# A change to a kernel

A Trainium2 kernel in Tile for eight cores. Each change is traced through the code before it is run; then its result is given, and at the end why.

## The inputs

From the reference program:

~~~python
kernel_name = 'mk_prb_d1_jaxref_r4_402321'
~~~

The reference program's inputs, by name, type and shape, before any split over the cores:

~~~text
L0_attn_x: bfloat16 [2, 4096, 256]
L0_attn_W_el: bfloat16 [256, 24]
L0_attn_b_el: bfloat16 [24]
L0_attn_W_le: bfloat16 [24, 256]
L0_attn_b_le: bfloat16 [256]
L0_ffn_w1: bfloat16 [256, 1024]
L0_ffn_b1: bfloat16 [1024]
L0_ffn_w2: bfloat16 [1024, 256]
L0_ffn_b2: bfloat16 [256]
~~~

## The kernel

This version passes the check below.

~~~python
import math
import ml_dtypes
import numpy as np
import concourse.bass as bass
import concourse.tile as tile
from concourse import mybir
from concourse.libnrt import (
    PhysicalAddress,
    get_dma_mask_from_physical,
    logical_to_physical_core_id,
)
N_CORES = 8
D_MODEL = 256
D_HID = 1024
N_TOK = 8192
TOK = N_TOK // N_CORES
P = 128
NT = TOK // P
NQ = 4
TQ = NT // NQ
NG = NT // 4
QTOK = TQ * P
NB = 24
HB = D_HID // P
CW = D_MODEL + NB
N_WARM = 10
PE = mybir.EngineType.PE
ACT = mybir.EngineType.Activation
DVE = mybir.EngineType.DVE
BF = mybir.dt.bfloat16
F32 = mybir.dt.float32
ALU = mybir.AluOpType
ACTF = mybir.ActivationFunctionType
AX = mybir.AxisListType
POOL = mybir.EngineType.Pool
SP = mybir.EngineType.SP
GOLAY_A = np.array(
    [
        [1, 1, 1, 0, 1, 1, 1, 0, 0, 0, 1, 1],
        [1, 1, 0, 1, 1, 1, 0, 0, 0, 1, 1, 0],
        [1, 0, 1, 1, 1, 0, 0, 0, 1, 1, 0, 1],
        [0, 1, 1, 1, 0, 0, 0, 1, 1, 0, 1, 1],
        [0, 0, 0, 0, 1, 1, 1, 1, 1, 1, 1, 1],
        [1, 1, 1, 1, 0, 0, 0, 0, 0, 0, 0, 0],
        [0, 0, 0, 0, 1, 1, 1, 1, 0, 0, 0, 0],
        [1, 1, 0, 0, 1, 1, 0, 0, 1, 1, 0, 0],
        [1, 0, 1, 0, 1, 0, 1, 0, 1, 0, 1, 0],
        [0, 1, 0, 1, 0, 1, 0, 1, 0, 1, 0, 1],
        [1, 0, 0, 1, 1, 0, 0, 1, 1, 0, 0, 1],
        [0, 1, 1, 0, 0, 1, 1, 0, 0, 1, 1, 0],
    ],
    dtype=np.float32,
)
def input_shard_spec():
    return {}
def _bf16_consts():
    n = np.arange(D_MODEL)
    ang = 2.0 * np.pi * np.outer(n, n) / D_MODEL
    hart = (np.cos(ang) + np.sin(ang)) / 16.0
    hart = hart.reshape(2, P, D_MODEL).transpose(1, 0, 2)
    return np.ascontiguousarray(hart).astype(ml_dtypes.bfloat16)
def _small_consts():
    hmat = np.concatenate([GOLAY_A.T, np.eye(12, dtype=np.float32)], axis=1)
    chk = np.zeros((P, 48), np.float32)
    for t in range(4):
        chk[32 * t : 32 * t + NB, 12 * t : 12 * t + 12] = hmat.T
    packed = np.ascontiguousarray(np.concatenate([np.eye(P), chk], axis=1).astype(ml_dtypes.bfloat16))
    packed = packed.view(np.float32)
    p = np.arange(P)
    e = p[:, None] * 8 + np.arange(8)[None, :]
    sc = np.array([2.0, 4.0, 8.0, 16.0, 32.0])
    inside = e[:, None, :] < (sc * sc)[None, :, None]
    limit = np.where(inside, 0.0, -3.0e38)
    lx = np.log(sc)
    den = 5.0 * np.sum(lx * lx) - np.sum(lx) ** 2
    coef = -(5.0 * lx - np.sum(lx)) / den
    val = e + 1.0
    table = coef[None, :, None] * np.log(val)[:, None, :]
    k = np.stack([p, p + P], axis=1)
    ka = np.abs(np.where(k < 128, k, k - 256)) / 256.0 + 1e-08
    base = np.concatenate([np.pi - ka, np.pi / 2 + ka], axis=1)
    slope = np.concatenate([-1.0 - 0.5 * ka, -1.0 - 0.1 * ka * ka], axis=1)
    quad = np.full((P, 4), -0.2)
    parts = [limit.reshape(P, 40), val, table.reshape(P, 40), base, slope, quad]
    return np.concatenate([packed] + [a.astype(np.float32) for a in parts], axis=1)
def kernel(tc: tile.TileContext, ins: dict, outs: list) -> None:
    nc = tc.nc
    out = outs[0]
    x = ins["L0_attn_x"][:, :, :].rearrange("b s d -> (b s) d")
    hart_d = nc.inline_tensor(_bf16_consts(), name="hart_c")
    cf_np = _small_consts()
    cf_d = nc.inline_tensor(cf_np, name="cf")
    CF = cf_np.shape[1]
    with (
        tc.sbuf_pool(name="sb", bufs=1) as sb,
        tc.psum_pool(name="ps_t", bufs=1) as ps_t,
        tc.psum_pool(name="ps_h", bufs=4) as ps_h,
        tc.psum_pool(name="ps_o", bufs=2) as ps_o,
        tc.psum_pool(name="ps_m", bufs=1) as ps_m,
    ):
        xs = sb.tile([P, 8], BF, name="xs")
        cf = sb.tile([P, CF], F32, name="cf_s")
        xt = [sb.tile([P, n, D_MODEL], BF, name=f"x{i}") for i, n in enumerate((1, 1, TQ, NT - 2 * TQ))]
        def xtile(t):
            return xt[t][:, 0, :] if t < 2 else xt[2][:, t - 2, :] if t < 4 else xt[3][:, t - 4, :]
        def xtiles(a, b):
            return xt[2][:, a - 2 : b - 2, :] if a < 4 else xt[3][:, a - 4 : b - 4, :]
        w1 = [sb.tile([P, 2, D_HID // 2], BF, name=f"w1{i}") for i in range(2)]
        w2 = sb.tile([P, HB, D_MODEL], BF, name="w2")
        hx = sb.tile([P, 2, D_MODEL], BF, name="hx")
        wel = sb.tile([P, 2, NB], BF, name="wel")
        b1r = sb.tile([HB, P], BF, name="b1r")
        belb = sb.tile([P, NB], BF, name="belb")
        w4 = sb.tile([P, 4, D_MODEL], BF, name="w4")
        w1v = ins["L0_ffn_w1"][:, :].rearrange("(c p) h -> p c h", p=P)
        nc.scalar.dma_start(out=xs[:], in_=x[0:4, :].rearrange("r (p e) -> (r p) e", e=8))
        hh = D_HID // 2
        for arm in tc.SwitchCoreId([SP], n=256):
            rank = arm.logical % N_CORES
            xm = x[rank * TOK : (rank + 1) * TOK, :].rearrange("(p t) d -> p t d", t=NT)
            for t in range(TQ):
                nc.sync.dma_start(out=xt[t][:], in_=xm[:, t : t + 1, :])
            nc.sync.dma_start(out=cf[:], in_=cf_d[:, :])
            nc.sync.dma_start(out=xt[2][:], in_=xm[:, TQ : 2 * TQ, :])
            nc.sync.dma_start(out=w1[0][:], in_=w1v[:, :, 0:hh])
            nc.sync.dma_start(out=w1[1][:], in_=w1v[:, :, hh:])
            nc.sync.dma_start(out=xt[3][:], in_=xm[:, 2 * TQ :, :])
        nc.sync.dma_start(out=hx[:], in_=hart_d[:, :, :])
        nc.sync.dma_start(out=w2[:], in_=ins["L0_ffn_w2"][:, :].rearrange("(c p) d -> p c d", p=P))
        nc.sync.dma_start(
            out=belb[:], in_=ins["L0_attn_b_el"][:].rearrange("(o n) -> o n", o=1).broadcast_to([P, NB])
        )
        warm = sb.tile([P, 256], BF, name="warm")
        nc.vector.memset(warm[:], 0.0)
        rowavg = sb.tile([P, P], BF, name="rowavg")
        nc.vector.memset(rowavg[:], 0.0)
        blkavg = sb.tile([P, 4], BF, name="blkavg")
        nc.vector.memset(blkavg[:], 0.0)
        for r in range(4):
            nc.vector.memset(rowavg[32 * r : 32 * r + 32, 32 * r : 32 * r + 32], 1.0 / D_MODEL)
        for b, n in enumerate((1, 2, 8, 32)):
            nc.vector.memset(blkavg[0:n, b : b + 1], 0.25 ** (b + 1))
        ones_b = sb.tile([P, P], BF, name="ones_b")
        nc.vector.memset(ones_b[:], 1.0)
        ones = sb.tile([P, P], F32, name="ones")
        nc.vector.memset(ones[:], 1.0)
        neg_half = sb.tile([P, 4], F32, name="neg_half")
        nc.vector.memset(neg_half[:], -0.5)
        eps = sb.tile([P, 1], F32, name="eps")
        nc.vector.memset(eps[:], 1e-05)
        junk = sb.tile([P, 3], F32, name="junk")
        nc.vector.memset(w4[:].rearrange("p t d -> p (t d)"), 0.0)
        bits = [sb.tile([P, 4, 32], BF, name=f"bits{g}") for g in range(NG)]
        for g in range(NG):
            nc.vector.memset(bits[g][:], 1.0)
        nc.gpsimd.dma_start(out=b1r[:], in_=ins["L0_ffn_b1"][:].rearrange("(c p) -> c p", p=P))
        nc.gpsimd.dma_start(out=wel[:], in_=ins["L0_attn_W_el"][:, :].rearrange("(c p) n -> p c n", p=P))
        for t in range(4):
            nc.sync.dma_start(out=w4[32 * t : 32 * t + NB, t, :], in_=ins["L0_attn_W_le"][:, :])
        for i, b in enumerate(("L0_attn_b_le", "L0_ffn_b2")):
            nc.sync.dma_start(
                out=w4[NB + i : NB + i + 1, :, :],
                in_=ins[b][:].rearrange("(o u d) -> o u d", o=1, u=1).broadcast_to([1, 4, D_MODEL]),
            )
        o = 0
        def cut(n):
            nonlocal o
            o += n
            return cf[:, o - n : o]
        packed = cut(P // 2 + 24).bitcast(BF)
        ident, chk = packed[:, 0:P], packed[:, P : P + 48]
        limit = cut(40).rearrange("p (b e) -> p b e", b=5)
        val = cut(8)
        table = cut(40)
        base, slope, quad = cut(4), cut(4), cut(4)
        pw = ps_o.tile([P, 512], F32, name="po")
        def warm_up(n):
            for _ in range(n):
                nc.tensor.matmul(pw[:, 0:256], lhsT=warm[:, 0:P], rhs=warm[:], start=True, stop=True)
        xnT = [sb.tile([P, 2, n * P], BF, name=f"xnT{q}") for q, n in enumerate((TQ, TQ, 2 * TQ))]
        mv = [sb.tile([P, 2], F32, name=f"mv{t}") for t in range(2)] + [None] * (NT - 2)
        rstd = [sb.tile([P, 1], F32, name=f"rstd{t}") for t in range(2)] + [None] * (NT - 2)
        mv4 = sb.tile([P, 4, 2], F32, name="mv4")
        rstd4 = sb.tile([P, 4], F32, name="rstd4")
        xn = [sb.tile([P, D_MODEL], BF, name=f"xn{t}") for t in range(NT)]
        mv2 = sb.tile([P, 2, 2], F32, name="mv2b")
        rstd2 = sb.tile([P, 2], F32, name="rstd2b")
        for t in range(2, NT):
            m, r, o = (mv2, rstd2, t - 2) if t < 4 else (mv4, rstd4, t - 4)
            mv[t], rstd[t] = m[:, o, :], r[:, o : o + 1]
        bst = [sb.tile([P, 6], F32, name=f"bst{t}") for t in range(NT)]
        def stats(t):
            nc.vector.bn_stats(out=bst[t][:], in_=xtile(t))
        def aggr(t):
            nc.vector.bn_aggr(out=mv[t][:], in_=bst[t][:])
        def root_act(t):
            nc.scalar.activation(
                out=rstd[t][:], in_=mv[t][:, 1:2], func=ACTF.Abs_reciprocal_sqrt, bias=eps[:], scale=1.0
            )
        def root_pool(r, v, n):
            nc.gpsimd.tensor_scalar(out=r, in0=v, scalar1=1e-05, scalar2=None, op0=ALU.add)
            nc.gpsimd.tensor_tensor(out=r, in0=r, in1=neg_half[:, 0:n], op=ALU.pow)
        def root_eps(t):
            nc.vector.tensor_scalar(out=rstd[t], in0=mv[t][:, 1:2], scalar1=1e-05, scalar2=None, op0=ALU.add)
            nc.gpsimd.tensor_tensor(out=rstd[t], in0=rstd[t], in1=neg_half[:, 0:1], op=ALU.pow)
        def norm(t):
            nc.vector.tensor_scalar(
                out=xn[t][:],
                in0=xtile(t),
                scalar1=mv[t][:, 0:1],
                scalar2=rstd[t][:],
                op0=ALU.subtract,
                op1=ALU.mult,
            )
        def new_pt():
            pt = ps_t.tile([P, 1024], BF, name="pt")
            return pt, pt[:, 0 : 2 * QTOK].rearrange("p (c t) -> p c t", c=2)
        def turn(t, ptv):
            tt = t % TQ
            for c in range(2):
                nc.tensor.transpose(ptv[:, c, tt * P : (tt + 1) * P], xn[t][:, c * P : (c + 1) * P], ident)
        pm = ps_m.tile([P, 512], F32, name="pm")
        mean = sb.tile([P, 5], F32, name="mean")
        xl = sb.tile([P, 5, 8], F32, name="xl")
        above = sb.tile([P, 5, 8], BF, name="above")
        hit = sb.tile([P, 5, 8], F32, name="hit")
        hsum = sb.tile([P, 1], F32, name="hsum")
        dd = sb.tile([P, 1], F32, name="dd")
        arg = sb.tile([P, 4], F32, name="arg")
        sn = sb.tile([P, 4], F32, name="sn")
        g = sb.tile([P, 2], F32, name="g")
        def dim_sums():
            pv = pm[:, 0:40].rearrange("p (b e) -> p b e", b=5)
            for b in range(5):
                lhsT = rowavg[:] if b == 4 else blkavg[:, b : b + 1].broadcast_to([P, P])
                n = 4 if b == 0 else 8
                nc.tensor.matmul(pv[:, b, 0:n], lhsT=lhsT, rhs=xs[:, 0:n], start=True, stop=True)
        def dim_means():
            pv = pm[:, 0:40].rearrange("p (b e) -> p b e", b=5)
            nc.vector.tensor_reduce(out=mean[:, 0:1], in_=pv[:, 0, 0:4], axis=AX.X, op=ALU.add)
            nc.vector.tensor_reduce(out=mean[:, 1:5], in_=pv[:, 1:5, :], axis=AX.X, op=ALU.add)
        def dim_mask():
            nc.gpsimd.tensor_tensor(out=xl[:], in0=xs[:].unsqueeze(1).broadcast_to([P, 5, 8]), in1=limit, op=ALU.add)
        def dim_above():
            nc.vector.tensor_tensor(
                out=above[:], in0=xl[:], in1=mean[:].unsqueeze(2).broadcast_to([P, 5, 8]), op=ALU.is_gt
            )
        def dim_count():
            for e in range(8):
                nc.tensor.matmul(pm[:, 40:45], lhsT=ones_b[:], rhs=above[:, :, e], start=e == 0, stop=e == 7)
        def dim_hit():
            nc.vector.tensor_tensor(
                out=hit[:],
                in0=val.unsqueeze(1).broadcast_to([P, 5, 8]),
                in1=pm[:, 40:45].unsqueeze(2).broadcast_to([P, 5, 8]),
                op=ALU.is_equal,
            )
        def dim_fit():
            hf = hit[:].rearrange("p b e -> p (b e)")
            nc.vector.scalar_tensor_tensor(
                out=hf, in0=hf, scalar=1.0, in1=table, op0=ALU.mult, op1=ALU.mult, accum_out=hsum[:]
            )
            nc.tensor.matmul(pm[:, 45:46], lhsT=ones[:], rhs=hsum[:], start=True, stop=True)
        def dim_clip():
            nc.vector.tensor_scalar(out=dd[:], in0=pm[:, 45:46], scalar1=1.0, scalar2=2.0, op0=ALU.max, op1=ALU.min)
        def horner(c0, c1):
            nc.vector.scalar_tensor_tensor(out=arg[:], in0=c0, scalar=dd[:], in1=c1, op0=ALU.mult, op1=ALU.add)
        hTs = [sb.tile([P, HB, n * P], BF, name=f"hT{q}") for q, n in enumerate((TQ, TQ, 2 * TQ))]
        def place(t):
            q = min(t // TQ, 2)
            return q, slice((t - q * TQ) * P, (t - q * TQ + 1) * P)
        def w1_of(hb, c):
            hh = HB // 2
            return w1[hb // hh][:, c, (hb % hh) * P : (hb % hh + 1) * P]
        def mm1_mul(ph, q, hh, ts):
            for i in range(2):
                for c in range(2):
                    nc.tensor.matmul(
                        ph[:, i, ts], lhsT=w1_of(2 * hh + i, c), rhs=xnT[q][:, c, ts], start=c == 0, stop=c == 1
                    )
        def mm1_act(ph, q, hh):
            for i in range(2):
                hb = 2 * hh + i
                nc.scalar.activation(
                    out=hTs[q][:, hb, :], in_=ph[:, i, :], func=ACTF.Gelu, bias=b1t[:, hb : hb + 1], scale=1.0
                )
        def mm1(q, hh):
            ph = ps_h.tile([P, 2, QTOK], F32, name="ph")
            mm1_mul(ph, q, hh, slice(0, QTOK))
            mm1_act(ph, q, hh)
        def mm1_wide(hb):
            ph = ps_h.tile([P, 2, QTOK], F32, name="ph")
            phf = ph[:].rearrange("p a t -> p (a t)")
            for c in range(2):
                nc.tensor.matmul(phf, lhsT=w1_of(hb, c), rhs=xnT[2][:, c, :], start=c == 0, stop=c == 1)
            nc.scalar.activation(
                out=hTs[2][:, hb, :], in_=phf, func=ACTF.Gelu, bias=b1t[:, hb : hb + 1], scale=1.0
            )
        b1t = sb.tile([P, HB], F32, name="b1t")
        nbel = sb.tile([P, NB], F32, name="nbel")
        hg = sb.tile([P, 2, D_MODEL], BF, name="hg")
        hwg = sb.tile([P, 2, NB], BF, name="hwg")
        cm = sb.tile([P, 2, D_MODEL], BF, name="cm")
        lm = sb.tile([P, 2, NB], BF, name="lm")
        cT = [sb.tile([P, P], BF, name=f"cT{g}") for g in range(NG)]
        def golay(gi):
            b = bits[gi]
            bf = b[:].rearrange("p t n -> p (t n)")
            pl = ps_m.tile([P, 512], F32, name="pm")
            plv = pl[:, 0 : 4 * 32].rearrange("p (t n) -> p t n", n=32)
            for t in range(4):
                q, ts = place(4 * gi + t)
                for c in range(2):
                    nc.tensor.matmul(
                        plv[:, t, 0:NB],
                        lhsT=xnT[q][:, c, ts],
                        rhs=lm[:, c, :],
                        start=c == 0,
                        stop=c == 1,
                    )
            nc.vector.tensor_tensor(
                out=b[:, :, 0:NB],
                in0=plv[:, :, 0:NB],
                in1=nbel[:].unsqueeze(1).broadcast_to([P, 4, NB]),
                op=ALU.is_gt,
            )
            yield
            bT = sb.tile([P, P], BF, name=f"bT{gi}")
            pt = ps_m.tile([P, 512], F32, name="pm")[:, 0 : P // 2].bitcast(BF)
            nc.tensor.transpose(pt, bf, ident)
            nc.vector.tensor_copy(out=bT[:], in_=pt)
            yield
            pk = ps_m.tile([P, 512], F32, name="pm")
            nc.tensor.matmul(pk[:, 0:48], lhsT=bT[:], rhs=chk, start=True, stop=True)
            syn = sb.tile([P, 4, 12], BF, name=f"syn{gi}")
            nc.vector.tensor_scalar(
                out=syn[:].rearrange("p t n -> p (t n)"), in0=pk[:, 0:48], scalar1=0.5, scalar2=None, op0=ALU.is_gt
            )
            wt = sb.tile([P, 4], F32, name=f"wt{gi}")
            yield
            nc.vector.tensor_reduce(out=wt[:], in_=syn[:], axis=AX.X, op=ALU.add)
            yield
            nc.vector.scalar_tensor_tensor(
                out=syn[:],
                in0=wt[:].unsqueeze(2).broadcast_to([P, 4, 12]),
                scalar=3.5,
                in1=syn[:],
                op0=ALU.is_le,
                op1=ALU.mult,
            )
            yield
            nc.vector.tensor_tensor(out=b[:, :, 0:12], in0=b[:, :, 0:12], in1=syn[:], op=ALU.not_equal)
            yield
            pt = ps_m.tile([P, 512], F32, name="pm")[:, 0 : P // 2].bitcast(BF)
            nc.tensor.transpose(pt, bf, ident)
            nc.vector.tensor_copy(out=cT[gi][:], in_=pt)
            yield
        def mm2_hb(t, dst, hb, start):
            q, ts = place(t)
            nc.tensor.matmul(dst, lhsT=hTs[q][:, hb, ts], rhs=w2[:, hb, :], start=start, stop=False)
        def mm2_lin(t, dst):
            q, ts = place(t)
            for c in range(2):
                nc.tensor.matmul(dst, lhsT=xnT[q][:, c, ts], rhs=cm[:, c, :], start=False, stop=False)
        def mm2_end(t, dst, stop=True):
            nc.tensor.matmul(dst, lhsT=cT[t // 4][:], rhs=w4[:, t % 4, :], start=False, stop=stop)
        chunks = [(0, 2)] + [(t, t + 1) for t in range(2, NT)]
        osb = [sb.tile([P, b - a, D_MODEL], BF, name=f"o{a}") for a, b in chunks]
        otile = [osb[k][:, t - a, :] for k, (a, b) in enumerate(chunks) for t in range(a, b)]
        def new_po():
            return ps_o.tile([P, TQ, D_MODEL], F32, name="po")
        def add_x(t, po):
            nc.vector.tensor_tensor(out=otile[t], in0=po[:, t % TQ, :], in1=xtile(t), op=ALU.add)
        def mm2(t):
            po = new_po()
            for hb in range(HB):
                mm2_hb(t, po[:, t % TQ, :], hb, hb == 0)
            mm2_lin(t, po[:, t % TQ, :])
            mm2_end(t, po[:, t % TQ, :])
            add_x(t, po)
        t0, t1 = slice(0, P), slice(P, 2 * P)
        with tc.manual_schedule(engines={PE, ACT, DVE, POOL}):
            nc.scalar.activation(out=junk[:, 0:1], in_=eps[:], func=ACTF.Abs_reciprocal_sqrt)
            warm_up(N_WARM)
            dim_sums()
            warm_up(6)
            stats(0)
            aggr(0)
            root_act(0)
            dim_means()
            stats(1)
            dim_mask()
            norm(0)
            aggr(1)
            root_act(1)
            dim_above()
            pt0, ptv0 = new_pt()
            turn(0, ptv0)
            nc.scalar.copy(out=xnT[0][:, :, t0], in_=ptv0[:, :, t0])
            nc.scalar.activation(out=junk[:, 1:2], in_=eps[:], func=ACTF.Sin)
            dim_count()
            warm_up(1)
            stats(2)
            norm(1)
            turn(1, ptv0)
            dim_hit()
            aggr(2)
            root_pool(rstd[2], mv[2][:, 1:2], 1)
            phs0 = [ps_h.tile([P, 2, QTOK], F32, name="ph") for hh in range(HB // 2)]
            mm1_mul(phs0[0], 0, 0, t0)
            dim_fit()
            ptb = pm[:, 256 : 256 + HB // 2].bitcast(BF)
            nc.tensor.transpose(ptb, b1r[:], ident[0:HB, 0:HB])
            mm1_mul(phs0[1], 0, 1, t0)
            stats(3)
            nc.vector.tensor_copy(out=xnT[0][:, :, t1], in_=ptv0[:, :, t1])
            dim_clip()
            aggr(3)
            horner(quad, slope)
            root_eps(3)
            horner(arg[:], base)
            nc.scalar.activation(out=sn[:], in_=arg[:], func=ACTF.Sin, scale=1.0)
            nc.scalar.activation(out=junk[:, 2:3], in_=eps[:], func=ACTF.Gelu)
            nc.gpsimd.tensor_tensor(out=g[:], in0=sn[:, 0:2], in1=sn[:, 2:4], op=ALU.mult)
            nc.vector.tensor_copy(out=b1t[:], in_=ptb)
            norm(2)
            norm(3)
            for hh in range(2):
                mm1_mul(phs0[hh], 0, hh, t1)
                mm1_act(phs0[hh], 0, hh)
            mm1_mul(phs0[2], 0, 2, slice(0, QTOK))
            mm1_act(phs0[2], 0, 2)
            pt1, ptv1 = new_pt()
            turn(2, ptv1)
            mm1_mul(phs0[3], 0, 3, slice(0, QTOK))
            mm1_act(phs0[3], 0, 3)
            hwp = pm[:, 64 : 64 + 2 * NB].rearrange("p (c n) -> p c n", c=2)
            for kb in range(2):
                for jb in range(2):
                    nc.tensor.matmul(
                        hwp[:, kb, :],
                        lhsT=hx[:, jb, kb * P : (kb + 1) * P],
                        rhs=wel[:, jb, :],
                        start=jb == 0,
                        stop=jb == 1,
                    )
            nc.vector.tensor_copy(out=xnT[1][:, :, t0], in_=ptv1[:, :, t0])
            turn(3, ptv1)
            for kb in range(2):
                nc.vector.tensor_scalar(
                    out=hg[:, kb, :], in0=hx[:, kb, :], scalar1=g[:, kb : kb + 1], scalar2=None, op0=ALU.mult
                )
            nc.vector.tensor_copy(out=xnT[1][:, :, t1], in_=ptv1[:, :, t1])
            nc.vector.tensor_tensor(
                out=hwg[:], in0=hwp, in1=g[:].unsqueeze(2).broadcast_to([P, 2, NB]), op=ALU.mult
            )
            def filtered(dst, src):
                for jb in range(2):
                    for kb in range(2):
                        nc.tensor.matmul(
                            dst[:, jb, :],
                            lhsT=hx[:, kb, jb * P : (jb + 1) * P],
                            rhs=src[:, kb, :],
                            start=kb == 0,
                            stop=kb == 1,
                        )
            ph4 = new_po()
            mm1_mul(ph4, 1, 0, t0)
            mm1_mul(ph4, 1, 0, t1)
            mm1_act(ph4, 1, 0)
            pc = new_pt()[0][:].bitcast(F32).rearrange("p (c d) -> p c d", c=2)
            filtered(pc, hg)
            lmp = pm[:, 128 : 128 + 2 * NB].rearrange("p (c n) -> p c n", c=2)
            filtered(lmp, hwg)
            nc.gpsimd.tensor_scalar(out=nbel[:], in0=belb[:], scalar1=-1.0, scalar2=None, op0=ALU.mult)
            stats(4)
            stats(5)
            aggr(4)
            aggr(5)
            nc.vector.tensor_copy(out=lm[:], in_=lmp)
            root_pool(rstd4[:, 0:2], mv4[:, 0:2, 1], 2)
            nc.vector.tensor_copy(out=cm[:, 0, :], in_=pc[:, 0, :])
            nc.vector.tensor_copy(out=cm[:, 1, :], in_=pc[:, 1, :])
            mm1(1, 1)
            g0 = golay(0)
            next(g0)
            po = new_po()
            def mm2_both(hb):
                for t in range(2):
                    mm2_hb(t, po[:, t, :], hb, hb == 0 and t == 0)
            mm2_both(0)
            stats(6)
            stats(7)
            aggr(6)
            aggr(7)
            root_pool(rstd4[:, 2:4], mv4[:, 2:4, 1], 2)
            mm1(1, 2)
            next(g0)
            norm(4)
            mm2_both(1)
            mm2_both(2)
            next(g0)
            next(g0)
            norm(5)
            mm1(1, 3)
            next(g0)
            mm2_both(3)
            next(g0)
            norm(6)
            norm(7)
            mm2_both(4)
            mm2_both(5)
            pt2, ptv2 = new_pt()
            turn(4, ptv2)
            turn(5, ptv2)
            nc.vector.tensor_copy(out=xnT[2][:, :, 0:QTOK], in_=ptv2)
            next(g0)
            mm2_both(6)
            mm2_both(7)
            for t in range(2):
                mm2_lin(t, po[:, t, :])
            pt3, ptv3 = new_pt()
            turn(6, ptv3)
            turn(7, ptv3)
            nc.vector.tensor_copy(out=xnT[2][:, :, QTOK:], in_=ptv3)
            for t in range(2):
                mm2_end(t, po[:, t, :], stop=t == 1)
            for t in range(2):
                add_x(t, po)
            po2 = new_po()
            dst2 = po2[:, 0, :]
            for hb in range(4):
                mm2_hb(2, dst2, hb, hb == 0)
            mm1_wide(0)
            mm1_wide(1)
            g1 = golay(1)
            next(g1)
            for hb in range(4, HB):
                mm2_hb(2, dst2, hb, False)
            next(g1)
            mm1_wide(2)
            next(g1)
            mm2_lin(2, dst2)
            mm2_end(2, dst2)
            next(g1)
            next(g1)
            next(g1)
            add_x(2, po2)
            mm1_wide(3)
            mm1_wide(4)
            next(g1)
            mm2(3)
            for hb in range(5, HB):
                mm1_wide(hb)
            for t in range(4, NT):
                mm2(t)
        groups = [[(1, 8)]] * 3 + [[(1, 4), (4, 8)]] * 4
        parts = [(k, lo, hi) for k in range(len(chunks)) for lo, hi in groups[k]]
        recv = [
            sb.tile([P, hi - lo, chunks[k][1] - chunks[k][0], D_MODEL], BF, name=f"recv{k}_{lo}") for k, lo, hi in parts
        ]
        outv = out[:, :, :].rearrange("b s d -> (b s) d").rearrange("(r p t) d -> p r t d", r=N_CORES, p=P)
        with tc.collective(
            replica_groups=[list(range(N_CORES))], shared_outs=[r[:] for r in recv], sems=len(parts)
        ) as cc:
            for arm in tc.SwitchCoreId([POOL, SP], n=256):
                rank = arm.logical % N_CORES
                phys0 = logical_to_physical_core_id(arm.logical - rank, arm.node_id_4, trn_type="TRN2")
                pa0 = PhysicalAddress.from_phys(phys0, node_id=arm.node_id_4)
                if rank == 0:
                    cc.wait_entry_barrier(synchronizes=[r[:] for r in recv])
                    for i, (k, lo, hi) in enumerate(parts):
                        a, b = chunks[k]
                        if lo == 1:
                            nc.sync.dma_start(out=outv[:, 0, a:b, :], in_=osb[k][:])
                        n_in = 0
                        for r in range(lo, hi):
                            ps = logical_to_physical_core_id(arm.logical - rank + r, arm.node_id_4, trn_type="TRN2")
                            n_in += bin(get_dma_mask_from_physical(ps, phys0)).count("1")
                        cc.wait_inc(cc.sems[i], n_in, acquire=[recv[i][:]])
                        nc.sync.dma_start(out=outv[:, lo:hi, a:b, :], in_=recv[i][:])
                else:
                    mask = get_dma_mask_from_physical(arm.pa.phys, phys0)
                    for i, (k, lo, hi) in enumerate(parts):
                        if lo <= rank < hi:
                            cc.remote_dma(
                                recv[i][:, rank - lo, :, :],
                                osb[k][:],
                                remote_sem=cc.sems[i],
                                pid=pa0.pnc,
                                routing_id=pa0.rid,
                                dma_engine_mask=mask,
                            )
~~~

## The check

Each version is built for the chip and then run in the instruction-level simulator with its race detector on. The run must end, and the outputs must be finite and agree with the reference within bounds. A version can fail by a data race, a semaphore race, a deadlock, NaN or inf, wrong values, a read of memory that it has not written, or a refusal by the build. The simulator fills memory that was never written with NaN and refuses most reads of bytes that still belong to an earlier tile. Tile gives a tile its slot at its first write; tiles of one tag take their slots in the order in which the code first writes them, while other ready work may be reordered; a deadlock over slots is found when the kernel is built.

## Change 1, to the kernel above

~~~diff
--- before.py
+++ after.py
@@ -111,7 +111,7 @@
         wel = sb.tile([P, 2, NB], BF, name="wel")
         b1r = sb.tile([HB, P], BF, name="b1r")
         belb = sb.tile([P, NB], BF, name="belb")
-        w4 = sb.tile([P, 4, D_MODEL], BF, name="w4")
+        w4 = sb.tile([P, D_MODEL], BF, name="w4")
         w1v = ins["L0_ffn_w1"][:, :].rearrange("(c p) h -> p c h", p=P)
         nc.scalar.dma_start(out=xs[:], in_=x[0:4, :].rearrange("r (p e) -> (r p) e", e=8))
         hh = D_HID // 2
@@ -149,18 +149,17 @@
         eps = sb.tile([P, 1], F32, name="eps")
         nc.vector.memset(eps[:], 1e-05)
         junk = sb.tile([P, 3], F32, name="junk")
-        nc.vector.memset(w4[:].rearrange("p t d -> p (t d)"), 0.0)
+        nc.vector.memset(w4[:], 0.0)
         bits = [sb.tile([P, 4, 32], BF, name=f"bits{g}") for g in range(NG)]
         for g in range(NG):
             nc.vector.memset(bits[g][:], 1.0)
         nc.gpsimd.dma_start(out=b1r[:], in_=ins["L0_ffn_b1"][:].rearrange("(c p) -> c p", p=P))
         nc.gpsimd.dma_start(out=wel[:], in_=ins["L0_attn_W_el"][:, :].rearrange("(c p) n -> p c n", p=P))
         for t in range(4):
-            nc.sync.dma_start(out=w4[32 * t : 32 * t + NB, t, :], in_=ins["L0_attn_W_le"][:, :])
+            nc.sync.dma_start(out=w4[32 * t : 32 * t + NB, :], in_=ins["L0_attn_W_le"][:, :])
         for i, b in enumerate(("L0_attn_b_le", "L0_ffn_b2")):
             nc.sync.dma_start(
-                out=w4[NB + i : NB + i + 1, :, :],
-                in_=ins[b][:].rearrange("(o u d) -> o u d", o=1, u=1).broadcast_to([1, 4, D_MODEL]),
+                out=w4[NB + i : P : 32, :], in_=ins[b][:].rearrange("(o d) -> o d", o=1).broadcast_to([4, D_MODEL])
             )
         o = 0
         def cut(n):
@@ -355,15 +354,16 @@
             nc.tensor.transpose(pt, bf, ident)
             nc.vector.tensor_copy(out=cT[gi][:], in_=pt)
             yield
-        def mm2_hb(t, dst, hb, start):
+        def mm2_hb(t, dst, hb, start, stop=False):
             q, ts = place(t)
-            nc.tensor.matmul(dst, lhsT=hTs[q][:, hb, ts], rhs=w2[:, hb, :], start=start, stop=False)
+            nc.tensor.matmul(dst, lhsT=hTs[q][:, hb, ts], rhs=w2[:, hb, :], start=start, stop=stop)
         def mm2_lin(t, dst):
             q, ts = place(t)
             for c in range(2):
                 nc.tensor.matmul(dst, lhsT=xnT[q][:, c, ts], rhs=cm[:, c, :], start=False, stop=False)
-        def mm2_end(t, dst, stop=True):
-            nc.tensor.matmul(dst, lhsT=cT[t // 4][:], rhs=w4[:, t % 4, :], start=False, stop=stop)
+        def mm2_fix(t, dst, start, stop):
+            r = slice(32 * (t % 4), 32 * (t % 4) + 32)
+            nc.tensor.matmul(dst, lhsT=cT[t // 4][r, :], rhs=w4[r, :], start=start, stop=stop)
         chunks = [(0, 2)] + [(t, t + 1) for t in range(2, NT)]
         osb = [sb.tile([P, b - a, D_MODEL], BF, name=f"o{a}") for a, b in chunks]
         otile = [osb[k][:, t - a, :] for k, (a, b) in enumerate(chunks) for t in range(a, b)]
@@ -371,12 +371,11 @@
             return ps_o.tile([P, TQ, D_MODEL], F32, name="po")
         def add_x(t, po):
             nc.vector.tensor_tensor(out=otile[t], in0=po[:, t % TQ, :], in1=xtile(t), op=ALU.add)
-        def mm2(t):
-            po = new_po()
+        def mm2_rest(t, po):
+            dst = po[:, t % TQ, :]
+            mm2_lin(t, dst)
             for hb in range(HB):
-                mm2_hb(t, po[:, t % TQ, :], hb, hb == 0)
-            mm2_lin(t, po[:, t % TQ, :])
-            mm2_end(t, po[:, t % TQ, :])
+                mm2_hb(t, dst, hb, False, hb == HB - 1)
             add_x(t, po)
         t0, t1 = slice(0, P), slice(P, 2 * P)
         with tc.manual_schedule(engines={PE, ACT, DVE, POOL}):
@@ -466,94 +465,100 @@
                         )
             ph4 = new_po()
             mm1_mul(ph4, 1, 0, t0)
-            mm1_mul(ph4, 1, 0, t1)
-            mm1_act(ph4, 1, 0)
-            pc = new_pt()[0][:].bitcast(F32).rearrange("p (c d) -> p c d", c=2)
+            pc = new_po()
             filtered(pc, hg)
             lmp = pm[:, 128 : 128 + 2 * NB].rearrange("p (c n) -> p c n", c=2)
             filtered(lmp, hwg)
+            mm1_mul(ph4, 1, 0, t1)
+            mm1_act(ph4, 1, 0)
             nc.gpsimd.tensor_scalar(out=nbel[:], in0=belb[:], scalar1=-1.0, scalar2=None, op0=ALU.mult)
             stats(4)
+            nc.vector.tensor_copy(out=lm[:], in_=lmp)
+            nc.vector.tensor_copy(out=cm[:, 0, :], in_=pc[:, 0, :])
+            nc.vector.tensor_copy(out=cm[:, 1, :], in_=pc[:, 1, :])
             stats(5)
+            mm1(1, 1)
+            g0 = golay(0)
+            next(g0)
             aggr(4)
             aggr(5)
-            nc.vector.tensor_copy(out=lm[:], in_=lmp)
             root_pool(rstd4[:, 0:2], mv4[:, 0:2, 1], 2)
-            nc.vector.tensor_copy(out=cm[:, 0, :], in_=pc[:, 0, :])
-            nc.vector.tensor_copy(out=cm[:, 1, :], in_=pc[:, 1, :])
-            mm1(1, 1)
-            g0 = golay(0)
-            next(g0)
             po = new_po()
             def mm2_both(hb):
                 for t in range(2):
                     mm2_hb(t, po[:, t, :], hb, hb == 0 and t == 0)
             mm2_both(0)
             stats(6)
+            mm1(1, 2)
+            next(g0)
+            mm2_both(1)
+            mm2_both(2)
             stats(7)
+            next(g0)
             aggr(6)
             aggr(7)
             root_pool(rstd4[:, 2:4], mv4[:, 2:4, 1], 2)
-            mm1(1, 2)
             next(g0)
             norm(4)
-            mm2_both(1)
-            mm2_both(2)
-            next(g0)
+            mm1(1, 3)
             next(g0)
             norm(5)
-            mm1(1, 3)
-            next(g0)
             mm2_both(3)
             next(g0)
+            pt4 = ps_t.tile([P, 1024], BF, name="pt")
+            ptv4 = pt4[:].rearrange("p (c t) -> p c t", c=2)
+            def turn4(t):
+                for c in range(2):
+                    nc.tensor.transpose(
+                        ptv4[:, c, (t - 4) * P : (t - 3) * P], xn[t][:, c * P : (c + 1) * P], ident
+                    )
+            turn4(4)
+            mm2_both(4)
+            turn4(5)
+            next(g0)
+            mm2_both(5)
             norm(6)
             norm(7)
-            mm2_both(4)
-            mm2_both(5)
-            pt2, ptv2 = new_pt()
-            turn(4, ptv2)
-            turn(5, ptv2)
-            nc.vector.tensor_copy(out=xnT[2][:, :, 0:QTOK], in_=ptv2)
-            next(g0)
             mm2_both(6)
+            turn4(6)
+            turn4(7)
+            nc.vector.tensor_copy(out=xnT[2][:, :, 0:QTOK], in_=ptv4[:, :, 0:QTOK])
+            nc.vector.tensor_copy(out=xnT[2][:, :, QTOK:], in_=ptv4[:, :, QTOK:])
             mm2_both(7)
             for t in range(2):
                 mm2_lin(t, po[:, t, :])
-            pt3, ptv3 = new_pt()
-            turn(6, ptv3)
-            turn(7, ptv3)
-            nc.vector.tensor_copy(out=xnT[2][:, :, QTOK:], in_=ptv3)
-            for t in range(2):
-                mm2_end(t, po[:, t, :], stop=t == 1)
+            po2 = new_po()
+            po3 = new_pt()[0][:].bitcast(F32).rearrange("p (c d) -> p c d", c=2)
+            mm2_fix(0, po[:, 0, :], False, False)
+            mm2_fix(2, po2[:, 0, :], True, False)
+            mm2_fix(3, po3[:, 1, :], True, False)
+            mm2_fix(1, po[:, 1, :], False, True)
             for t in range(2):
                 add_x(t, po)
-            po2 = new_po()
-            dst2 = po2[:, 0, :]
-            for hb in range(4):
-                mm2_hb(2, dst2, hb, hb == 0)
             mm1_wide(0)
             mm1_wide(1)
             g1 = golay(1)
             next(g1)
-            for hb in range(4, HB):
-                mm2_hb(2, dst2, hb, False)
+            mm2_rest(2, po2)
             next(g1)
             mm1_wide(2)
             next(g1)
-            mm2_lin(2, dst2)
-            mm2_end(2, dst2)
-            next(g1)
-            next(g1)
-            next(g1)
-            add_x(2, po2)
+            next(g1)
+            next(g1)
+            next(g1)
             mm1_wide(3)
             mm1_wide(4)
             next(g1)
-            mm2(3)
+            mm2_rest(3, po3)
             for hb in range(5, HB):
                 mm1_wide(hb)
+            pos = [new_po(), new_po()]
+            pos.append(ps_m.tile([P, 512], F32, name="pm")[:].rearrange("p (c d) -> p c d", c=2))
+            pos.append(new_pt()[0][:].bitcast(F32).rearrange("p (c d) -> p c d", c=2))
             for t in range(4, NT):
-                mm2(t)
+                mm2_fix(t, pos[t - 4][:, t % TQ, :], True, False)
+            for t in range(4, NT):
+                mm2_rest(t, pos[t - 4])
         groups = [[(1, 8)]] * 3 + [[(1, 4), (4, 8)]] * 4
         parts = [(k, lo, hi) for k in range(len(chunks)) for lo, hi in groups[k]]
         recv = [
~~~

### Trace

1. The hunks, in order.
   - `w4` shrinks from [P,4,256] to [P,256]; its memset and its `W_le` DMAs follow.
   - The two bias DMAs now write `w4[NB + i : P : 32, :]`.
   - `mm2_hb` gains `stop`. `mm2_end` becomes `mm2_fix`, a 32-row slice of `cT` and `w4`. `mm2` becomes `mm2_rest`.
   - `pc` moves from tag `pt` to tag `po`, and the `filtered` calls move ahead of the second half of `ph4`.
   - DVE and PE work around `golay(0)` is reordered.
   - One `pt4` replaces `pt2` and `pt3`.
   - `po2` and `po3` open early, with fixes in the order 0, 2, 3, 1.
   - The tail opens four accumulators, `pos`, in tags po, po, pm, pt.

2. `w4` contents. `W_le` lands on rows 32t..32t+23. `w4[24:128:32]` names rows 24, 56, 88, 120, and i=1 names 25, 57, 89, 121. That is four rows each, matching `broadcast_to([4, D_MODEL])`. Rows 26..31 of each block stay zero from the memset. `bits` is 1.0 in columns 24..31, so rows 32t+24..32t+31 of `cT` are 1 and each bias is added once. The row step is in dim 0 of a DMA, where the partition belongs. The Trainium skill's one-row step rule is for compute operands, and no compute operand here steps rows. The values close.

3. `mm2_fix` operands: `cT[t // 4][r, :]` has K=32, M=128 and `w4[r, :]` has K=32, N=256. Both start at 0, 32, 64 or 96, which are allowed row positions. The matmul is therefore a row tile, no longer the full array. That matters for banks in step 9.

4. Tag `po`, two slots. First writes run `pw`, `ph4`, `pc`, `po`, `po2`, `pos[0]`, `pos[1]`. `pw` ends with `warm_up(1)`, so `pc` can take its slot. `po` first writes at `mm2_both(0)`, after the ACT read `mm1_act(ph4, 1, 0)`, which is earlier in program order. `po2` follows the two `cm` copies of `pc`. `pos[0]` follows `add_x(0)` and `add_x(1)`; `pos[1]` follows `add_x(2)`. Every release is issued earlier than its waiter, so no cycle appears.

5. Tag `pt`, one slot: `pt0`, `pt1`, `pt4`, `po3`, `pos[3]`. `pt4` waits for `xnT[1][:, :, t1]`. `po3` first writes at `mm2_fix(3, ...)`, after both `xnT[2]` copies, which depend on `turn4(7)`, earlier on PE. `pos[3]` waits for `add_x(3)`, fed by `mm2_rest(3, po3)`, also earlier. Tag `pm`: `pos[2]` follows the last `cT[1]` copy. Banks total 1+4+2+1 = 8, unchanged.

6. Generators. `golay` has seven yields. `next(g0)` occurs after `mm1(1, 1)`, after `mm1(1, 2)`, after `stats(7)`, after the second `root_pool`, after `mm1(1, 3)`, after `mm2_both(3)` and after `turn4(5)`: seven, so `cT[0]` is written before `mm2_fix(0)`. `next(g1)` occurs once, once after `mm2_rest(2)`, once after `mm1_wide(2)`, three times, and once after `mm1_wide(4)`: seven, so `cT[1]` exists before `mm2_fix(4)`.

7. Moved reads. `lm` is copied from `lmp` before `golay(0)` reads it, and `pm` is released by that copy. `norm(4)` follows `aggr(4)` and the first `root_pool`; `norm(6)` and `norm(7)` follow the second. `turn4(4)` and `turn4(5)` follow `norm(4)` and `norm(5)`. `turn4(6)` and `turn4(7)` follow `norm(6)` and `norm(7)`. `ptv4` covers 2×512 BF elements, 2048 bytes, and `(t - 4) * P` reaches 512 at t=7. All closed.

8. Written bits. `po` has `start` only at hb 0, t 0; t 1 finds cleared bits and overwrites. `mm2_fix(2)` and `mm2_fix(3)` start alone in their banks, and so do the four tail fixes. In `mm2_rest`, `mm2_lin` and every hb use start False and accumulate; hb 7 stops. `add_x` indexes `t % TQ`, the half that was written: 0 for 2, 1 for 3, then 0, 1, 0, 1. The sums are the same set of terms as before.

9. Row tiles and banks. The fixes for the first half are
   `mm2_fix(0, po[:, 0, :], False, False)`, `mm2_fix(2, po2...)`, `mm2_fix(3, po3...)`, `mm2_fix(1, po[:, 1, :], False, True)`.
   Row positions are 0, 64, 96, 32. Fixes 0 and 1 both write `po`, one 2 KiB bank, on all four quadrants, at disjoint columns. Is anything ordering the two writes?
   - The Trainium skill's TensorE page says matmuls in distinct row groups run concurrently, with starts about 4 ns apart. With N=256 a warm matmul streams for about 107 ns, so two intervening issues do not cover fix 0.
   - The skill's PSUM page says different row tiles may not access one bank at the same time, that software must keep them apart, and that disjoint columns still collide.
   - Dependency tracking gives two PE instructions queue order only, which across row tiles does not separate the writes.

10. Does an intervening wait separate them? Fix 3 needs the `pt` slot, so it waits for the two DVE copies of `ptv4`. Those depend on `turn4(7)`, which precedes fix 0. The wait may hold PE long enough: the copies take roughly 2×(120+512)/0.96 ns, about 1.3 µs, while PE has `mm2_both(7)` and four `mm2_lin` matmuls, about 0.65 µs. On that schedule fix 0 is finished before fix 1 starts. This is timing only: neither semaphore edge includes the completion of fix 0. Fix 2's slot was freed by reads that are also earlier. No printed edge orders fix 0 before fix 1.

11. The tail compared. Fixes 4..7 use `pos[0]`..`pos[3]`, four separate banks, so concurrent row tiles are safe there. After fix 7, `mm2_lin(4)` uses all rows and so shares row groups with the fixes. Before fix 0, the full-array `mm2_lin(1)` likewise overlaps its rows. Among the fixes, only the pair 0 and 1 shares one tile's bank across row tiles.

12. Weighing. Values, slots, generator counts and operand starts close. The one open fault is the unordered pair of row-tile writes into the bank of `po`, a PSUM bank conflict. The 0, 2, 3, 1 order and the `pt` wait make an actual overlap less likely, so a timing-based detector could let it through, while an ordering-based one would report it. The forecast is a race on that bank, with a pass the main alternative.

Verdict before the run: it fails with a data race (chance of passing: 42 in 100).

### Result

The version failed with a data race.

~~~text
concourse.bass_interp.WorkerRaceCondition: Worker process crashed during simulation: 1 (exit code 1), 2 (exit code 1), 3 (exit code 1), 4 (exit code 1), 5 (exit code 1), 6 (exit code 1), 7 (exit code 1), 8 (exit code 1)
Worker 1 raised bass_rust.PsumBankConflict: PSUM bank conflict (core 0): PE WRITE(po_2183) and the earlier PE WRITE(po_2183) both use PSUM bank 5, partitions 0-31, and nothing orders them: the earlier instruction is PE instruction #271 and engine PE is only synchronized with PE instructions through #257. PSUM collision: two Tensor Engine matmuls from different row tiles (stationary operands at SBUF partitions 0 and 32, tiling mode 32x128) write the same PSUM bank quadrant (partitions 0-127 and 0-127) without ordering. The PE array runs different row tiles of one tiling mode concurrently; on tr [cut]
Prior Instruction I-2256 :  PE Matmult wait:S[DMAHW0_88]>=48 out=[dt.float32@po_2183_set:[[512, 128], [1, 256]]] in=[dt.bfloat16@w4_122_set:[[256, 32], [1, 256]], dt.bfloat16@cT0_2003_set:[[128, 32], [1, 128]]] start_tensor_calc=False stop_tensor_calc=False tile_size=(32, 128) tile_position=(0, 0) ldweights=False  update:S[PE_88]++1 layer=timed_kernel
Current Instruction I-2259 :  PE Matmult wait:S[DMAHW4_88]>=32 out=[dt.float32@po_2183_set+256:[[512, 128], [1, 256]]] in=[dt.bfloat16@w4_122_set+8192:[[256, 32], [1, 256]], dt.bfloat16@cT0_2003_set+4096:[[128, 32], [1, 128]]] start_tensor_calc=False stop_tensor_calc=True tile_size=(32, 128) tile_position=(32, 0) ldweights=False  update:S[PE_88]++1 layer=timed_kernel
Prior Instruction Traceback:
File "kernel.py", line 532, in kernel
mm2_fix(0, po[:, 0, :], False, False)
File "kernel.py", line 366, in mm2_fix
nc.tensor.matmul(dst, lhsT=cT[t // 4][r, :], rhs=w4[r, :], start=start, stop=stop)
~~~

## Trying a fix

Steps 9 and 10 found it: I-2256, #271, is `mm2_fix(0, ...)` at row 0; I-2259 is `mm2_fix(1, ...)` at row 32; both write bank 5, with PE synchronized only through #257. Fix 1 must wait for fix 0's completion; `add_x(0, po)` between them carries that through DVE.

~~~diff
--- before.py
+++ after.py
@@ -531,9 +531,9 @@
             po3 = new_pt()[0][:].bitcast(F32).rearrange("p (c d) -> p c d", c=2)
             mm2_fix(0, po[:, 0, :], False, False)
+            add_x(0, po)
             mm2_fix(2, po2[:, 0, :], True, False)
             mm2_fix(3, po3[:, 1, :], True, False)
             mm2_fix(1, po[:, 1, :], False, True)
-            for t in range(2):
-                add_x(t, po)
+            add_x(1, po)
             mm1_wide(0)
             mm1_wide(1)
~~~

`add_x(0, po)` waits for fix 0, and Tile serializes its read with the later PE write into that bank, so fix 1 waits for both. The first half has all its terms by then. DVE has no work waiting on fix 1 ahead of it, so no cycle appears. The risks are a read before the bank's only `stop`, and a second fault in the tail that the first one hid; the four tail fixes use separate banks, which favours a pass. Chance of passing: 84 in 100.

The patched version stopped with an error in the simulator.

~~~text
concourse.bass_interp.WorkerFailure: Worker process crashed during simulation: 1 (exit code 1), 2 (exit code 1), 3 (exit code 1), 4 (exit code 1), 5 (exit code 1), 6 (exit code 1), 7 (exit code 1), 8 (exit code 1)
Worker 1 raised RuntimeError: Attempt to read from psum tensor po_2183 but that data is in the middle of an accumulation group.
(The other workers' errors are in this exception's `raised`, and on stderr.)
~~~

### A second try, on top of the first

The run shows that the first patch fell short: its cause was not refuted, but its ordering read broke another rule. `add_x(0, po)` read `po_2183` before the bank's only `stop`, which `mm2_fix(1, ...)` carries, so the simulator refused data in the middle of an accumulation group. A repair has to order fix 1 after fix 0 without reading `po` in between. `golay(1)` supplies that edge. Its first step issues PE matmuls into `plv` after fix 0, and DVE's `is_gt` waits for them and writes `bits[1]`. Its second step starts with the PE transpose of `bf`, which waits for that DVE write. Matmuls complete in program order, so fix 1 placed after the second `next(g1)` is ordered after fix 0. Both `add_x` calls then follow the stop.

~~~diff
--- before.py
+++ after.py
@@ -531,9 +531,6 @@
             po3 = new_pt()[0][:].bitcast(F32).rearrange("p (c d) -> p c d", c=2)
             mm2_fix(0, po[:, 0, :], False, False)
-            add_x(0, po)
             mm2_fix(2, po2[:, 0, :], True, False)
             mm2_fix(3, po3[:, 1, :], True, False)
-            mm2_fix(1, po[:, 1, :], False, True)
-            add_x(1, po)
             mm1_wide(0)
             mm1_wide(1)
@@ -542,4 +539,7 @@
             mm2_rest(2, po2)
             next(g1)
+            mm2_fix(1, po[:, 1, :], False, True)
+            for t in range(2):
+                add_x(t, po)
             mm1_wide(2)
             next(g1)
~~~

The transpose's wait on DVE carries PE past the `plv` matmuls, hence past fix 0, before fix 1 issues, and nothing reads `po` until fix 1 has stopped the group. `po` keeps its slot longer, but its release still precedes the first writes of `pos[0]` and `pos[1]`, so no slot cycle appears. The remaining risk is a later fault, in the tail or in the sends, that neither run has reached; the separate tail banks make a pass likely. Chance of passing: 89 in 100.

The patched version passed the check.

The pass confirms that fix 1, placed behind the second step of `golay(1)`, is ordered after fix 0, and that `po` is read only after its stop; the patched version was not run on a chip. The second try's "A repair has to order fix 1 after fix 0" is too strict: separate banks for the two row tiles, or fixes over all 128 rows as in `mm2_end`, would also remove the conflict. The patch cures the fault by using a wait that was already there. It gives up the adjacent run of four fixes, and tile 0 and 1's `add_x` calls now come after `mm2_rest(2, po2)`.

## Why change 1 failed

The rule that decides the case is in the message and on the Trainium skill's PSUM page: TensorE may run different row tiles of one tiling mode together, so queue order does not separate their writes to one bank, disjoint columns included. The first kernel's `mm2_end` used all 128 rows, with zeros in `w4`, so no 32-row tiles met in the bank of `po`.

The first try showed a second rule: the simulator refuses a read of an accumulation group that has not been stopped. The same page allows a synchronised read of a partial sum on hardware, so this refusal is the simulator's.

A run of the failing version on the chip can end with an error: the PSUM page measured error 1004 for such pairs at 4 or more fp32 columns, and each write here has 256. Whether these two overlap in time on a chip was not measured.

The trace in hindsight. The forecast was right. Step 9 decided it.

Step 7 is false in "`(t - 4) * P` reaches 512 at t=7": (7-4)×128 = 384, and it is the slice end `(t - 3) * P` that reaches 512. The conclusion that `ptv4` holds 512 columns per half stands.

Step 10's timing is an estimate. Its doubt, whether the `pt` wait orders fix 0, is settled for the checker, which reported the pair as unordered in spite of that wait. Step 12's thought that a timing-based detector could let it through is likewise settled. The patched version has a wait on PE work issued after fix 0, which the `pt` wait is not. The recounts of seven yields, banks 1+4+2+1 = 8 and 256/2.4, about 107 ns, hold.

To carry over. When a change slices a matmul's contraction rows into row tiles, check each pair of different row tiles that writes one PSUM bank and quadrant, disjoint columns included. Give the tiles separate banks, or look for a wait that covers the earlier write's completion, since queue order on TensorE is not enough. Do not make that wait from a read of a group that is still open, which the simulator refuses.
